# A change to a kernel

A Trainium2 kernel in Tile. Each change is traced through the code before it is run; then its result is given, and at the end why.

## The inputs

From the reference program:

~~~python
kernel_name = 'mk_macaron_d1_jaxref_r8_9a9d88'
~~~

The reference program's inputs, by name, type and shape:

~~~text
L0_attn_X: float32 [16, 256, 256]
L0_attn_Wq: float32 [256, 512]
L0_attn_Wk: float32 [256, 256]
L0_attn_Wv: float32 [256, 256]
L0_attn_Wo: float32 [512, 256]
L0_ffn_w_norm: float32 [256]
L0_ffn_w_router: float32 [256, 32]
L0_ffn_w_gate: float32 [32, 256, 176]
L0_ffn_w_up: float32 [32, 256, 176]
L0_ffn_w_down: float32 [32, 176, 256]
L0_ffn_sw_gate: float32 [256, 704]
L0_ffn_sw_up: float32 [256, 704]
L0_ffn_sw_down: float32 [704, 256]
L0_ffn_w_shared_gate: float32 [256, 1]
~~~

## The kernel

This version passes the check below.

~~~python
from contextlib import ExitStack
import numpy as np
import concourse.bass as bass
import concourse.tile as tile
from concourse import mybir
from concourse._compat import with_exitstack
F32 = mybir.dt.float32
BF16 = mybir.dt.bfloat16
I32 = mybir.dt.int32
AF = mybir.ActivationFunctionType
ALU = mybir.AluOpType
AX = mybir.AxisListType
PSUM = bass.MemoryType.PSUM
DRAM = bass.MemoryType.DRAM
P = 128
NB, T, C = 16, 256, 256
NTOK = NB * T
NT = NTOK // P
GT = 4
NG = NT // GT
GW = GT * P
NH, NKV, HD = 16, 8, 32
E, TOPK, F = 32, 4, 176
FH = F // 2
FS = 704
FC = [(0, 128), (128, 128), (256, 128), (384, 128), (512, 128), (640, 64)]
CAP = 128
LN_EPS = 1e-5
RMS_EPS = 1e-6
SOFTCAP = 50.0
QK_SCALE = 256.0 ** -0.5
TINY = float(np.finfo(np.float32).tiny)
XW = C + E
_COLS = {}
_n = 0
for _name, _w in [("ident", P), ("rot", P), ("cos", T), ("sin", T), ("triu", P), ("iota", CAP),
                  ("ustrict", NT), ("last", P), ("slot", 1), ("spare", 1), ("base", 1)]:
    _COLS[_name] = (_n, _w)
    _n += _w
NCONST = _n
def _constants():
    k = np.zeros((P, NCONST), np.float32)
    def put(name, value):
        o, w = _COLS[name]
        k[: value.shape[0], o : o + w] = value
    put("ident", np.eye(P))
    rot = np.zeros((P, P))
    for h in range(P // HD):
        for d in range(HD // 2):
            rot[h * HD + d + HD // 2, h * HD + d] = -1.0
            rot[h * HD + d, h * HD + d + HD // 2] = 1.0
    put("rot", rot)
    inv = (1.0 / np.float32(10000.0) ** (np.arange(0, HD, 2).astype(np.float32) / np.float32(HD))).astype(np.float32)
    freqs = np.arange(T, dtype=np.float32)[:, None] * inv[None, :]
    emb = np.concatenate([freqs, freqs], -1)
    put("cos", np.tile(np.cos(emb).T, (P // HD, 1)))
    put("sin", np.tile(np.sin(emb).T, (P // HD, 1)))
    put("triu", np.triu(np.ones((P, P))))
    put("iota", np.tile(np.arange(CAP) + 0.5, (P, 1)))
    put("ustrict", np.triu(np.ones((NT, NT)), 1))
    last = np.zeros((NT, P))
    last[NT - 1] = 1.0
    put("last", last)
    p = np.arange(P)[:, None]
    put("slot", p + 0.5)
    put("spare", p + NTOK - P)
    put("base", p * P)
    return k
@with_exitstack
def macaron_kernel(ctx: ExitStack, tc: tile.TileContext, X, Wq, Wk, Wv, Wo, w_norm, w_router, w_gate, w_up,
                   w_down, sw_gate, sw_up, sw_down, w_shared_gate, consts, out):
    nc = tc.nc
    xf = X.rearrange("b t c -> (b t) c")
    of = out.rearrange("b t c -> (b t) c")
    cpool = ctx.enter_context(tc.tile_pool(name="consts", bufs=1))
    dram = ctx.enter_context(tc.tile_pool(name="dram", bufs=1, space=DRAM))
    stat = ctx.enter_context(tc.tile_pool(name="stat", bufs=4))
    rows = ctx.enter_context(tc.tile_pool(name="rows", bufs=3))
    ps2 = ctx.enter_context(tc.tile_pool(name="ps2", bufs=2, space=PSUM))
    ps1 = ctx.enter_context(tc.tile_pool(name="ps1", bufs=2, space=PSUM))
    kc = cpool.tile([P, NCONST], F32, name="kc")
    nc.sync.dma_start(kc, consts)
    def const(name, parts=P):
        o, w = _COLS[name]
        return kc[:parts, o : o + w]
    ident, rot = const("ident"), const("rot")
    cosb = const("cos").unsqueeze(1).to_broadcast([P, 2, T])
    sinb = const("sin").unsqueeze(1).to_broadcast([P, 2, T])
    slot = const("slot")
    triu = cpool.tile([P, P], BF16, name="triu")
    nc.vector.tensor_copy(triu, const("triu"))
    zero = cpool.tile([P, XW], F32, name="zero")
    nc.gpsimd.memset(zero, 0.0)
    eps_ln = cpool.tile([P, 1], F32, name="eps_ln")
    nc.gpsimd.memset(eps_ln, LN_EPS)
    eps_rms = cpool.tile([P, 1], F32, name="eps_rms")
    nc.gpsimd.memset(eps_rms, RMS_EPS)
    wnorm = cpool.tile([P, C], F32, name="wnorm")
    nc.sync.dma_start(wnorm, w_norm.partition_broadcast(P))
    wr = cpool.tile([P, 2, E + 1], F32, name="wr")
    nc.sync.dma_start(wr[:, :, 0:E], w_router.rearrange("(c p) e -> p c e", p=P))
    nc.sync.dma_start(wr[:, :, E : E + 1], w_shared_gate.rearrange("(c p) e -> p c e", p=P))
    x = cpool.tile([P, NT, C], F32, name="x")
    for g in range(NG):
        nc.sync.dma_start(
            x[:, g * GT : (g + 1) * GT, :], xf[g * GW : (g + 1) * GW, :].rearrange("(t p) c -> p t c", p=P)
        )
    swg = cpool.tile([P, 2, FS], F32, name="swg")
    nc.sync.dma_start(swg, sw_gate.rearrange("(c p) f -> p c f", p=P))
    swu = cpool.tile([P, 2, FS], F32, name="swu")
    nc.sync.dma_start(swu, sw_up.rearrange("(c p) f -> p c f", p=P))
    swd = cpool.tile([P, len(FC), C], F32, name="swd")
    nc.sync.dma_start(swd[:, 0:5, :], sw_down[0:640, :].rearrange("(c p) d -> p c d", p=P))
    nc.sync.dma_start(swd[0:64, 5, :], sw_down[640:FS, :])
    wq = cpool.tile([P, 2, 2, 2, P], F32, name="wq")
    for c in range(2):
        for m in range(2):
            for s in range(2):
                nc.sync.dma_start(
                    wq[:, c, m, s].rearrange("p (i d) -> p i d", d=HD),
                    Wq[c * P : (c + 1) * P, m * 256 : (m + 1) * 256]
                    .rearrange("p (i s d) -> p s i d", s=2, d=HD)[:, s],
                )
    wk = cpool.tile([P, 2, C], F32, name="wk")
    nc.sync.dma_start(wk, Wk.rearrange("(c p) d -> p c d", p=P))
    wv = cpool.tile([P, 2, C], F32, name="wv")
    nc.sync.dma_start(wv, Wv.rearrange("(c p) d -> p c d", p=P))
    wo = cpool.tile([P, 2, 2, C], F32, name="wo")
    for m in range(2):
        for i in range(4):
            nc.sync.dma_start(
                wo[HD * i : HD * (i + 1), m],
                Wo.rearrange("(m i s d) c -> m i d s c", m=2, i=4, s=2)[m, i],
            )
    ones = cpool.tile([P, HD], F32, name="ones")
    nc.gpsimd.memset(ones, 1.0)
    xnT = cpool.tile([P, 2, NTOK], F32, name="xnT")
    mask = cpool.tile([P, E, NT], BF16, name="mask")
    gate = cpool.tile([P, NT], F32, name="gate")
    xtab, acc = [], []
    for n in range(2):
        xt_ = dram.tile([NTOK + CAP, XW], F32, name=f"xtab{n}")
        nc.sync.dma_start(xt_[NTOK:, :], zero)
        ac_ = dram.tile([NTOK + CAP, C], F32, name=f"acc{n}")
        r = (NTOK + CAP) // P
        nc.sync.dma_start(
            ac_.rearrange("(p r) d -> p r d", r=r), zero[:, 0:C].unsqueeze(1).to_broadcast([P, r, C])
        )
        xtab.append(xt_)
        acc.append(ac_)
    def moments(g):
        mv = stat.tile([P, GT, 2], F32, name="mv")
        for t in range(GT):
            st = stat.tile([P, 6], F32, name="st")
            nc.vector.bn_stats(st, x[:, g * GT + t, :])
            nc.vector.bn_aggr(mv[:, t, :], st)
        s1 = stat.tile([P, GT], F32, name="s1")
        nc.scalar.activation(s1, mv[:, :, 1], AF.Sqrt, bias=eps_ln)
        nc.vector.reciprocal(s1, s1)
        return mv, s1
    def route(n, g):
        mv, s1 = moments(g)
        s2 = stat.tile([P, GT], F32, name="s2")
        nc.vector.tensor_mul(s2, s1, s1)
        nc.vector.tensor_mul(s2, s2, mv[:, :, 1])
        nc.scalar.activation(s2, s2, AF.Sqrt, bias=eps_rms)
        nc.vector.reciprocal(s2, s2)
        xr = rows.tile([P, GT, XW], F32, name="xr", bufs=2)
        yield
        for t in range(GT):
            i = g * GT + t
            h = rows.tile([P, C], F32, name="h")
            nc.vector.tensor_scalar(h, x[:, i, :], mv[:, t, 0:1], s1[:, t : t + 1], ALU.subtract, ALU.mult)
            nc.vector.scalar_tensor_tensor(xr[:, t, 0:C], h, s2[:, t : t + 1], wnorm, ALU.mult, ALU.mult)
            nc.vector.scalar_tensor_tensor(x[:, i, :], h, 0.5, x[:, i, :], ALU.mult, ALU.add)
            pt = ps1.tile([P, 2, P], F32, tag="mm", name="pt")
            for c in range(2):
                nc.tensor.transpose(pt[:, c, :], xr[:, t, c * P : (c + 1) * P], ident)
            nc.scalar.copy(xnT[:, :, i * P : (i + 1) * P], pt)
            pl = ps1.tile([P, E + 1], F32, tag="mm", name="pl")
            for c in range(2):
                nc.tensor.matmul(
                    pl, lhsT=xnT[:, c, i * P : (i + 1) * P], rhs=wr[:, c, :], start=(c == 0), stop=(c == 1)
                )
            lg = stat.tile([P, E + 1], F32, name="lg")
            nc.vector.tensor_copy(lg, pl)
            nc.vector.tensor_copy(gate[:, i : i + 1], lg[:, E : E + 1])
            top = stat.tile([P, 8], F32, name="top")
            nc.vector.max(top, lg[:, 0:E])
            nmax = stat.tile([P, 1], F32, name="nmax")
            nc.vector.tensor_scalar_mul(nmax, top[:, 0:1], -1.0)
            ex = stat.tile([P, E], F32, name="ex")
            tot = stat.tile([P, 1], F32, name="tot")
            nc.scalar.activation(ex, lg[:, 0:E], AF.Exp, bias=nmax, accum_out=tot)
            nc.vector.reciprocal(tot, tot)
            pr = stat.tile([P, E + 4], F32, name="pr")
            nc.vector.memset(pr[:, E : E + 4], -1.0)
            nc.vector.tensor_scalar_mul(ex, ex, tot)
            nc.vector.scalar_tensor_tensor(pr[:, 0:E], ex, TINY, ex, ALU.is_ge, ALU.mult)
            nc.vector.max(top, pr[:, 0:E])
            nc.vector.memset(top[:, TOPK:8], -1.0)
            hit = stat.tile([P, E + 4], F32, name="hit")
            nc.vector.match_replace(hit, top, pr, 2.0)
            nc.vector.tensor_single_scalar(mask[:, :, i], hit[:, 0:E], 1.5, ALU.is_gt)
            nc.gpsimd.tensor_copy(xr[:, t, C:XW], pr[:, 0:E])
            yield
        nc.sync.dma_start(xtab[n][g * GW : (g + 1) * GW, :].rearrange("(t p) c -> p t c", p=P), xr)
    def slots(pool, idx):
        EG = 8
        iota = const("iota", NT).unsqueeze(1).to_broadcast([NT, EG, CAP])
        for q in range(E // EG):
            pc = ps2.tile([P, EG, P], F32, tag="big", name="pc")
            for e in range(EG):
                nc.tensor.matmul(pc[:NT, e, :], lhsT=mask[:, q * EG + e, :], rhs=triu, start=True, stop=True)
            cum = pool.tile([NT, EG, P + 1], F32, name="cum")
            nc.scalar.copy(cum[:, :, 0:P], pc[:NT])
            cnt = pool.tile([NT, EG], F32, name="cnt")
            nc.vector.tensor_copy(cnt, cum[:, :, P - 1])
            px = ps1.tile([P, EG], F32, tag="mm", name="px")
            nc.tensor.matmul(px[:NT, :], lhsT=const("ustrict", NT), rhs=cnt, start=True, stop=True)
            lo = pool.tile([NT, EG], F32, name="lo")
            nc.vector.tensor_copy(lo, px[:NT, :])
            hi = pool.tile([NT, EG], F32, name="hi")
            nc.vector.tensor_add(hi, lo, cnt)
            pn = ps1.tile([P, EG], F32, tag="mm", name="pn")
            nc.tensor.matmul(pn, lhsT=const("last", NT), rhs=hi, start=True, stop=True)
            empty = pool.tile([P, EG], F32, name="empty")
            nc.vector.tensor_scalar(empty, pn, slot, const("spare"), ALU.is_le, ALU.mult)
            nc.vector.tensor_add(cum[:, :, 0:P], cum[:, :, 0:P], lo.unsqueeze(2).to_broadcast([NT, EG, P]))
            nc.vector.tensor_copy(cum[:, :, P : P + 1], const("base", NT).unsqueeze(1).to_broadcast([NT, EG, 1]))
            sel = pool.tile([NT, EG, CAP], F32, name="sel")
            nc.vector.tensor_tensor(sel, iota, lo.unsqueeze(2).to_broadcast([NT, EG, CAP]), ALU.is_ge)
            past = pool.tile([NT, EG, CAP], F32, name="past")
            nc.vector.tensor_tensor(past, iota, hi.unsqueeze(2).to_broadcast([NT, EG, CAP]), ALU.is_ge)
            nc.gpsimd.tensor_sub(sel, sel, past)
            row = pool.tile([P, EG], F32, name="row")
            for e0 in range(0, EG, 3):
                ne = min(3, EG - e0)
                pa = ps1.tile([P, 3, P + 1], F32, tag="mm", name="pa")
                for e in range(ne):
                    nc.tensor.matmul(pa[:, e, :], lhsT=sel[:, e0 + e, :], rhs=cum[:, e0 + e, :], start=True, stop=True)
                le = pool.tile([P, 3, P], F32, name="le")
                nc.vector.tensor_single_scalar(le[:, :ne, :], pa[:, :ne, 0:P], slot, ALU.is_le)
                nc.vector.tensor_reduce(row[:, e0 : e0 + ne], le[:, :ne, :], AX.X, ALU.add)
                nc.vector.tensor_add(row[:, e0 : e0 + ne], row[:, e0 : e0 + ne], pa[:, :ne, P])
            nc.vector.tensor_add(idx[:, q * EG : (q + 1) * EG], row, empty)
    def shared(pool, g, sg):
        act = pool.tile([P, len(FC), GW], F32, name="act", bufs=2)
        cols = slice(g * GW, (g + 1) * GW)
        for k, (f0, fw) in enumerate(FC):
            pg = ps2.tile([P, 2, GW], F32, tag="big", name="pg")
            for s, w in enumerate((swg, swu)):
                for c in range(2):
                    nc.tensor.matmul(
                        pg[:fw, s, :], lhsT=w[:, c, f0 : f0 + fw], rhs=xnT[:, c, cols], start=(c == 0), stop=(c == 1)
                    )
            si = pool.tile([P, GW], F32, name="si", bufs=2)
            nc.scalar.activation(si[:fw, :], pg[:fw, 0, :], AF.Silu)
            nc.vector.tensor_mul(act[:fw, k, :], si[:fw, :], pg[:fw, 1, :])
        for t in range(GT):
            i = g * GT + t
            po = ps1.tile([P, C], F32, tag="mm", name="po")
            for k, (f0, fw) in enumerate(FC):
                nc.tensor.matmul(
                    po, lhsT=act[:fw, k, t * P : (t + 1) * P], rhs=swd[:fw, k, :], start=(k == 0),
                    stop=(k == len(FC) - 1),
                )
            nc.vector.scalar_tensor_tensor(x[:, i, :], po, sg[:, i : i + 1], x[:, i, :], ALU.mult, ALU.add)
    def expert(pool, n, e, idx):
        wgu = pool.tile([P, 2, 2, F], F32, name="wgu", bufs=4)
        nc.sync.dma_start(wgu[:, 0], w_gate[e].rearrange("(c p) f -> p c f", p=P))
        nc.sync.dma_start(wgu[:, 1], w_up[e].rearrange("(c p) f -> p c f", p=P))
        wd = pool.tile([FH, 2, C], F32, name="wd", bufs=4)
        nc.sync.dma_start(wd, w_down[e].rearrange("(c p) d -> p c d", p=FH))
        xg = pool.tile([P, XW], F32, name="xg", bufs=4)
        nc.gpsimd.indirect_dma_start(
            out=xg, out_offset=None, in_=xtab[n],
            in_offset=bass.IndirectOffsetOnAxis(ap=idx[:, e : e + 1], axis=0),
            bounds_check=NTOK + CAP - 1, oob_is_err=True,
        )
        pt = ps1.tile([P, 2, P], F32, tag="mm", name="pte")
        for c in range(2):
            nc.tensor.transpose(pt[:, c, :], xg[:, c * P : (c + 1) * P], ident)
        xgT = pool.tile([P, 2, P], F32, name="xgT", bufs=2)
        nc.scalar.copy(xgT, pt)
        pg = ps1.tile([P, 2, 2, P], F32, tag="aux", name="pge")
        for s in range(2):
            for k in range(2):
                for c in range(2):
                    nc.tensor.matmul(
                        pg[:FH, s, k, :], lhsT=wgu[:, s, c, k * FH : (k + 1) * FH], rhs=xgT[:, c, :],
                        start=(c == 0), stop=(c == 1),
                    )
        si = pool.tile([FH, 2, P], F32, name="sie", bufs=2)
        nc.scalar.activation(si, pg[:FH, 0], AF.Silu)
        nc.vector.tensor_mul(si, si, pg[:FH, 1])
        po = ps1.tile([P, C], F32, tag="aux", name="poe")
        for k in range(2):
            nc.tensor.matmul(po, lhsT=si[:, k, :], rhs=wd[:, k, :], start=(k == 0), stop=(k == 1))
        y = pool.tile([P, C], F32, name="y", bufs=3)
        nc.vector.tensor_scalar(y, po, xg[:, C + e : C + e + 1], 0.5, ALU.mult, ALU.mult)
        nc.gpsimd.indirect_dma_start(
            out=acc[n], out_offset=bass.IndirectOffsetOnAxis(ap=idx[:, e : e + 1], axis=0),
            in_=y, in_offset=None, bounds_check=NTOK + CAP - 1, oob_is_err=True, compute_op=ALU.add,
        )
    def experts_and_shared(n):
        with tc.tile_pool(name=f"ffn{n}", bufs=2) as pool:
            idx = pool.tile([P, E], I32, name="idx", bufs=1)
            sg = pool.tile([P, NT], F32, name="sg", bufs=1)
            with tc.tile_pool(name=f"slots{n}", bufs=1) as sp:
                slots(sp, idx)
            nc.scalar.activation(sg, gate, AF.Sigmoid)
            nc.vector.tensor_scalar_mul(sg, sg, 0.5)
            per = -(-E // (NG - 1))
            for g in range(NG):
                shared(pool, g, sg)
                for e in range(g * per, min(E, (g + 1) * per)):
                    expert(pool, n, e, idx)
    def add_experts(pool, n, g, bufs):
        a = pool.tile([P, GT, C], F32, name="a", bufs=bufs)
        nc.sync.dma_start(a, acc[n][g * GW : (g + 1) * GW, :].rearrange("(t p) c -> p t c", p=P))
        nc.gpsimd.tensor_add(x[:, g * GT : (g + 1) * GT, :], x[:, g * GT : (g + 1) * GT, :], a)
    def project(pool, g, made):
        add_experts(pool, 0, g, 1)
        mv, s1 = moments(g)
        hT = pool.tile([P, 2, GW], F32, name="hT", bufs=1)
        v = pool.tile([P, GT, NKV, HD], F32, name="v", bufs=2)
        qT = pool.tile([P, 2, 2, GW], F32, name="qT", bufs=2)
        kT = pool.tile([P, 2, GW], F32, name="kT", bufs=2)
        made.extend([qT, kT, v])
        yield
        for t in range(GT):
            h = rows.tile([P, C], F32, name="h")
            nc.vector.tensor_scalar(
                h, x[:, g * GT + t, :], mv[:, t, 0:1], s1[:, t : t + 1], ALU.subtract, ALU.mult
            )
            pt = ps1.tile([P, 2, P], F32, tag="mm", name="pta")
            for c in range(2):
                nc.tensor.transpose(pt[:, c, :], h[:, c * P : (c + 1) * P], ident)
            nc.vector.tensor_copy(hT[:, :, t * P : (t + 1) * P], pt)
            pv = ps1.tile([P, C], F32, tag="mm", name="pv")
            for c in range(2):
                nc.tensor.matmul(
                    pv, lhsT=hT[:, c, t * P : (t + 1) * P], rhs=wv[:, c, :], start=(c == 0), stop=(c == 1)
                )
            nc.vector.tensor_copy(v[:, t], pv.rearrange("p (h d) -> p h d", d=HD))
            yield
        for m in range(2):
            parts = [(kT[:, m, :], wk[:, :, m * P : (m + 1) * P])]
            parts += [(qT[:, m, s, :], wq[:, :, m, s, :]) for s in range(2)]
            for dst, weights in parts:
                pq = ps2.tile([P, 2, GW], F32, tag="big", name="pq")
                for c in range(2):
                    nc.tensor.matmul(
                        pq[:, 0, :], lhsT=weights[:, c, :], rhs=hT[:, c, :], start=(c == 0), stop=(c == 1)
                    )
                q0 = pool.tile([P, GW], F32, name="q0", bufs=2)
                nc.scalar.copy(q0, pq[:, 0, :])
                nc.tensor.matmul(pq[:, 1, :], lhsT=rot, rhs=q0, start=True, stop=True)
                qs = pool.tile([P, 2, T], F32, name="qs", bufs=2)
                nc.vector.tensor_mul(qs, pq[:, 1, :].rearrange("p (b t) -> p b t", t=T), sinb)
                qc = pool.tile([P, 2, T], F32, name="qc", bufs=2)
                nc.gpsimd.tensor_mul(qc, q0.rearrange("p (b t) -> p b t", t=T), cosb)
                nc.vector.tensor_add(dst.rearrange("p (b t) -> p b t", t=T), qs, qc)
                yield
    def attention(pool, g, qT, kT, v, others):
        def scores(b, m):
            t0 = b * T
            pa = pool.tile([P, 4, 2, T], F32, name="pa", bufs=2)
            pb = pool.tile([P, 4, 2, P], F32, name="pb", bufs=2)
            for dst, k0, w in ((pa, 0, T), (pb, P, P)):
                for i0 in (0, 2):
                    sc = ps2.tile([P, 2, 2 * T], F32, tag="big", name="sc")
                    for j in range(2):
                        r = slice(HD * (i0 + j), HD * (i0 + j + 1))
                        nc.tensor.matmul(
                            sc[:, j, 0 : 2 * w].rearrange("p (s t) -> p s t", s=2),
                            lhsT=kT[r, m, t0 + k0 : t0 + k0 + P], rhs=qT[r, m, :, t0 + T - w : t0 + T],
                            start=True, stop=True,
                        )
                    part = dst[:, i0 : i0 + 2].rearrange("p j s t -> p j (s t)")
                    nc.scalar.activation(part, sc[:, :, 0 : 2 * w], AF.Tanh, scale=QK_SCALE / SOFTCAP)
                    nc.scalar.activation(part, part, AF.Exp, scale=SOFTCAP)
                    diag = dst[:, i0 : i0 + 2, :, 0:P].rearrange("p j s t -> p (j s) t")
                    nc.gpsimd.affine_select(
                        out=diag, in_=diag, compare_op=ALU.is_ge, fill=0.0,
                        base=0, pattern=[[0, 4], [1, P]], channel_multiplier=-1,
                    )
            return pa, pb
        yT = [None]
        def values(b, m, pa, pb):
            if m == 0:
                yT[0] = pool.tile([P, 2, 2, T], F32, name="yT", bufs=2)
            y = ps1.tile([P, 2, T], F32, tag="aux", name="y")
            den = ps1.tile([P, 2, T], F32, tag="aux", name="den")
            for late in range(2):
                for dst in (y, den):
                    for i in range(4):
                        r = slice(HD * i, HD * (i + 1))
                        w = ones if dst is den else v[:, 2 * b + late, 4 * m + i, :]
                        if late:
                            nc.tensor.matmul(dst[r, :, P:T], lhsT=w, rhs=pb[:, i], start=False, stop=True)
                        else:
                            nc.tensor.matmul(dst[r], lhsT=w, rhs=pa[:, i], start=True, stop=False)
            dT = pool.tile([P, 2 * T // HD, HD], F32, name="dT", bufs=1)
            nc.vector.transpose(dT.rearrange("p n d -> p (n d)"), den.rearrange("p s t -> p (s t)"))
            rc = stat.tile([P, 2 * T // HD, 1], F32, name="rc")
            nc.vector.reciprocal(rc, dT[:, :, 0:1])
            rb = pool.tile([P, 2 * T // HD, HD], F32, name="rb", bufs=1)
            nc.vector.transpose(rb, rc.to_broadcast([P, 2 * T // HD, HD]))
            nc.vector.tensor_mul(
                yT[0][:, m].rearrange("p s t -> p (s t)"), y.rearrange("p s t -> p (s t)"),
                rb.rearrange("p n d -> p (n d)"),
            )
        def project_out(b):
            for qh in range(2):
                t = g * GT + 2 * b + qh
                po = ps1.tile([P, C], F32, tag="mm", name="poa")
                for c in range(4):
                    nc.tensor.matmul(
                        po, lhsT=yT[0][:, c // 2, c % 2, qh * P : (qh + 1) * P], rhs=wo[:, c // 2, c % 2, :],
                        start=(c == 0), stop=(c == 3),
                    )
                nc.vector.tensor_add(x[:, t, :], po, x[:, t, :])
        ahead = []
        units = [(b, m) for b in range(2) for m in range(2)]
        for u in units + [None]:
            if u is not None:
                ahead.append((u, scores(*u)))
            if len(ahead) > 1 or u is None:
                (b, m), pab = ahead.pop(0)
                values(b, m, *pab)
                if m == 1:
                    project_out(b)
            for work in others:
                for _ in range(4):
                    next(work, None)
        run(*others)
    def run(*works):
        for work in works:
            for _ in work:
                pass
    for g in range(NG):
        run(route(0, g))
    experts_and_shared(0)
    with tc.tile_pool(name="attn", bufs=1) as pool:
        made = []
        run(project(pool, 0, made))
        for g in range(NG):
            ready, made, others = made, [], []
            if g + 1 < NG:
                others.append(project(pool, g + 1, made))
            if g:
                others.append(route(1, g - 1))
            attention(pool, g, *ready, others)
        run(route(1, NG - 1))
    experts_and_shared(1)
    with tc.tile_pool(name="last", bufs=2) as pool:
        for g in range(NG):
            add_experts(pool, 1, g, 2)
            nc.sync.dma_start(
                of[g * GW : (g + 1) * GW, :].rearrange("(t p) c -> p t c", p=P), x[:, g * GT : (g + 1) * GT, :]
            )
_INS = ["L0_attn_X", "L0_attn_Wq", "L0_attn_Wk", "L0_attn_Wv", "L0_attn_Wo", "L0_ffn_w_norm", "L0_ffn_w_router",
        "L0_ffn_w_gate", "L0_ffn_w_up", "L0_ffn_w_down", "L0_ffn_sw_gate", "L0_ffn_sw_up", "L0_ffn_sw_down",
        "L0_ffn_w_shared_gate"]
def kernel(**inputs):
    import concourse.bacc as bacc
    from concourse.bass_utils import run_bass_kernel_spmd
    nc = bacc.Bacc("TRN2", target_bir_lowering=False, num_devices=1)
    arrays, args = {}, []
    given = {name: np.ascontiguousarray(inputs[name]) for name in _INS}
    given["constants"] = _constants()
    for name, a in given.items():
        arrays[f"in_{name}"] = a
        args.append(nc.dram_tensor(f"in_{name}", a.shape, mybir.dt.from_np(a.dtype), kind="ExternalInput").ap())
    args.append(nc.dram_tensor("out_0", (NB, T, C), F32, kind="ExternalOutput").ap())
    with tile.TileContext(nc) as tc:
        macaron_kernel(tc, *args)
    return run_bass_kernel_spmd(nc, [arrays], core_ids=[0]).results[0]["out_0"]
~~~

## The check

Each version is built for the chip and then run in the instruction-level simulator with its race detector on. The run must end, and the outputs must be finite and agree with the reference within bounds. A version can fail by a data race, a semaphore race, a deadlock, NaN or inf, wrong values, a read of memory that it has not written, or a refusal by the build. The simulator fills memory that was never written with NaN and refuses most reads of bytes that still belong to an earlier tile. Tile gives a tile its slot at its first write; tiles of one tag take their slots in the order in which the code first writes them, while other ready work may be reordered; a deadlock over slots is found when the kernel is built. The race detector takes semaphore waits and drains, with what follows from them, as order. Queue order serves between TensorE's matmuls and transposes, except in the row-tile case below; on another engine it does not order a compute instruction's write after an earlier compute instruction's read, whatever the distance. It also counts as data races, when nothing orders them, two engines on one PSUM bank and 32-partition quadrant, reads included; two matmuls from different row tiles of one tiling mode into one bank and quadrant; and two Pool instructions in which different Q7 cores both read or both write the same 16 partitions, the cores being counted from each operand's start partition. A wait on an engine's compute instruction covers its earlier compute instructions. Most reads of SBUF or PSUM bytes last written under another tensor's name are refused, padding included.

## Change 1, to the kernel above

~~~diff
--- before.py
+++ after.py
@@ -31,9 +31,10 @@
 QK_SCALE = 256.0 ** -0.5
 TINY = float(np.finfo(np.float32).tiny)
 XW = C + E
+AHEAD = 4000
 _COLS = {}
 _n = 0
-for _name, _w in [("ident", P), ("rot", P), ("cos", T), ("sin", T), ("triu", P), ("iota", CAP),
+for _name, _w in [("ident", P), ("cos", T), ("sin", T), ("triu", P), ("iota", CAP),
                   ("ustrict", NT), ("last", P), ("slot", 1), ("spare", 1), ("base", 1)]:
     _COLS[_name] = (_n, _w)
     _n += _w
@@ -44,17 +45,12 @@
         o, w = _COLS[name]
         k[: value.shape[0], o : o + w] = value
     put("ident", np.eye(P))
-    rot = np.zeros((P, P))
-    for h in range(P // HD):
-        for d in range(HD // 2):
-            rot[h * HD + d + HD // 2, h * HD + d] = -1.0
-            rot[h * HD + d, h * HD + d + HD // 2] = 1.0
-    put("rot", rot)
     inv = (1.0 / np.float32(10000.0) ** (np.arange(0, HD, 2).astype(np.float32) / np.float32(HD))).astype(np.float32)
     freqs = np.arange(T, dtype=np.float32)[:, None] * inv[None, :]
     emb = np.concatenate([freqs, freqs], -1)
     put("cos", np.tile(np.cos(emb).T, (P // HD, 1)))
-    put("sin", np.tile(np.sin(emb).T, (P // HD, 1)))
+    sign = np.where(np.arange(HD) < HD // 2, -1.0, 1.0)
+    put("sin", np.tile(np.sin(emb).T * sign[:, None], (P // HD, 1)))
     put("triu", np.triu(np.ones((P, P))))
     put("iota", np.tile(np.arange(CAP) + 0.5, (P, 1)))
     put("ustrict", np.triu(np.ones((NT, NT)), 1))
@@ -76,14 +72,14 @@
     dram = ctx.enter_context(tc.tile_pool(name="dram", bufs=1, space=DRAM))
     stat = ctx.enter_context(tc.tile_pool(name="stat", bufs=4))
     rows = ctx.enter_context(tc.tile_pool(name="rows", bufs=3))
-    ps2 = ctx.enter_context(tc.tile_pool(name="ps2", bufs=2, space=PSUM))
+    banks = [None]
     ps1 = ctx.enter_context(tc.tile_pool(name="ps1", bufs=2, space=PSUM))
     kc = cpool.tile([P, NCONST], F32, name="kc")
     nc.sync.dma_start(kc, consts)
     def const(name, parts=P):
         o, w = _COLS[name]
         return kc[:parts, o : o + w]
-    ident, rot = const("ident"), const("rot")
+    ident = const("ident")
     cosb = const("cos").unsqueeze(1).to_broadcast([P, 2, T])
     sinb = const("sin").unsqueeze(1).to_broadcast([P, 2, T])
     slot = const("slot")
@@ -209,7 +205,7 @@
         EG = 8
         iota = const("iota", NT).unsqueeze(1).to_broadcast([NT, EG, CAP])
         for q in range(E // EG):
-            pc = ps2.tile([P, EG, P], F32, tag="big", name="pc")
+            pc = banks[0].tile([P, EG, P], F32, tag="big", name="pc")
             for e in range(EG):
                 nc.tensor.matmul(pc[:NT, e, :], lhsT=mask[:, q * EG + e, :], rhs=triu, start=True, stop=True)
             cum = pool.tile([NT, EG, P + 1], F32, name="cum")
@@ -248,7 +244,7 @@
         act = pool.tile([P, len(FC), GW], F32, name="act", bufs=2)
         cols = slice(g * GW, (g + 1) * GW)
         for k, (f0, fw) in enumerate(FC):
-            pg = ps2.tile([P, 2, GW], F32, tag="big", name="pg")
+            pg = banks[0].tile([P, 2, GW], F32, tag="big", name="pg")
             for s, w in enumerate((swg, swu)):
                 for c in range(2):
                     nc.tensor.matmul(
@@ -304,7 +300,11 @@
             in_=y, in_offset=None, bounds_check=NTOK + CAP - 1, oob_is_err=True, compute_op=ALU.add,
         )
     def experts_and_shared(n):
-        with tc.tile_pool(name=f"ffn{n}", bufs=2) as pool:
+        with (
+            tc.tile_pool(name=f"ffn{n}", bufs=2) as pool,
+            tc.tile_pool(name=f"ps2{n}", bufs=2, space=PSUM, reuse_waits="tile") as ps2,
+        ):
+            banks[0] = ps2
             idx = pool.tile([P, E], I32, name="idx", bufs=1)
             sg = pool.tile([P, NT], F32, name="sg", bufs=1)
             with tc.tile_pool(name=f"slots{n}", bufs=1) as sp:
@@ -349,19 +349,17 @@
             parts = [(kT[:, m, :], wk[:, :, m * P : (m + 1) * P])]
             parts += [(qT[:, m, s, :], wq[:, :, m, s, :]) for s in range(2)]
             for dst, weights in parts:
-                pq = ps2.tile([P, 2, GW], F32, tag="big", name="pq")
+                pq = ps1.tile([P, GW], F32, tag="mm", name="pq")
                 for c in range(2):
-                    nc.tensor.matmul(
-                        pq[:, 0, :], lhsT=weights[:, c, :], rhs=hT[:, c, :], start=(c == 0), stop=(c == 1)
-                    )
-                q0 = pool.tile([P, GW], F32, name="q0", bufs=2)
-                nc.scalar.copy(q0, pq[:, 0, :])
-                nc.tensor.matmul(pq[:, 1, :], lhsT=rot, rhs=q0, start=True, stop=True)
+                    nc.tensor.matmul(pq, lhsT=weights[:, c, :], rhs=hT[:, c, :], start=(c == 0), stop=(c == 1))
                 qs = pool.tile([P, 2, T], F32, name="qs", bufs=2)
-                nc.vector.tensor_mul(qs, pq[:, 1, :].rearrange("p (b t) -> p b t", t=T), sinb)
+                nc.vector.stream_shuffle(
+                    qs.rearrange("p b t -> p (b t)"), pq, [(d + HD // 2) % HD for d in range(HD)]
+                )
                 qc = pool.tile([P, 2, T], F32, name="qc", bufs=2)
-                nc.gpsimd.tensor_mul(qc, q0.rearrange("p (b t) -> p b t", t=T), cosb)
-                nc.vector.tensor_add(dst.rearrange("p (b t) -> p b t", t=T), qs, qc)
+                nc.vector.tensor_mul(qc, pq.rearrange("p (b t) -> p b t", t=T), cosb)
+                nc.gpsimd.tensor_mul(qs, qs, sinb)
+                nc.gpsimd.tensor_add(dst.rearrange("p (b t) -> p b t", t=T), qs, qc)
                 yield
     def attention(pool, g, qT, kT, v, others):
         def scores(b, m):
@@ -369,22 +367,26 @@
             pa = pool.tile([P, 4, 2, T], F32, name="pa", bufs=2)
             pb = pool.tile([P, 4, 2, P], F32, name="pb", bufs=2)
             for dst, k0, w in ((pa, 0, T), (pb, P, P)):
-                for i0 in (0, 2):
-                    sc = ps2.tile([P, 2, 2 * T], F32, tag="big", name="sc")
-                    for j in range(2):
-                        r = slice(HD * (i0 + j), HD * (i0 + j + 1))
+                sc = psc.tile([P, 4, 2 * T], F32, tag="sc", name="sc")
+                with tc.high_priority(AHEAD):
+                    for i in range(4):
+                        r = slice(HD * i, HD * (i + 1))
                         nc.tensor.matmul(
-                            sc[:, j, 0 : 2 * w].rearrange("p (s t) -> p s t", s=2),
+                            sc[:, i, 0 : 2 * w].rearrange("p (s t) -> p s t", s=2),
                             lhsT=kT[r, m, t0 + k0 : t0 + k0 + P], rhs=qT[r, m, :, t0 + T - w : t0 + T],
                             start=True, stop=True,
                         )
-                    part = dst[:, i0 : i0 + 2].rearrange("p j s t -> p j (s t)")
-                    nc.scalar.activation(part, sc[:, :, 0 : 2 * w], AF.Tanh, scale=QK_SCALE / SOFTCAP)
+                n = 2 * T // w
+                for i0 in range(0, 4, n):
+                    part = dst[:, i0 : i0 + n].rearrange("p j s t -> p j (s t)")
+                    nc.scalar.activation(part, sc[:, i0 : i0 + n, 0 : 2 * w], AF.Tanh, scale=QK_SCALE / SOFTCAP)
+                for i0 in range(0, 4, n):
+                    part = dst[:, i0 : i0 + n].rearrange("p j s t -> p j (s t)")
                     nc.scalar.activation(part, part, AF.Exp, scale=SOFTCAP)
-                    diag = dst[:, i0 : i0 + 2, :, 0:P].rearrange("p j s t -> p (j s) t")
+                    diag = dst[:, i0 : i0 + n, :, 0:P].rearrange("p j s t -> p (j s) t")
                     nc.gpsimd.affine_select(
                         out=diag, in_=diag, compare_op=ALU.is_ge, fill=0.0,
-                        base=0, pattern=[[0, 4], [1, P]], channel_multiplier=-1,
+                        base=0, pattern=[[0, 2 * n], [1, P]], channel_multiplier=-1,
                     )
             return pa, pb
         yT = [None]
@@ -393,15 +395,19 @@
                 yT[0] = pool.tile([P, 2, 2, T], F32, name="yT", bufs=2)
             y = ps1.tile([P, 2, T], F32, tag="aux", name="y")
             den = ps1.tile([P, 2, T], F32, tag="aux", name="den")
-            for late in range(2):
-                for dst in (y, den):
-                    for i in range(4):
-                        r = slice(HD * i, HD * (i + 1))
-                        w = ones if dst is den else v[:, 2 * b + late, 4 * m + i, :]
-                        if late:
-                            nc.tensor.matmul(dst[r, :, P:T], lhsT=w, rhs=pb[:, i], start=False, stop=True)
-                        else:
-                            nc.tensor.matmul(dst[r], lhsT=w, rhs=pa[:, i], start=True, stop=False)
+            def product(dst, i, late):
+                r = slice(HD * i, HD * (i + 1))
+                w = ones if dst is den else v[:, 2 * b + late, 4 * m + i, :]
+                if late:
+                    return nc.tensor.matmul(dst[r, :, P:T], lhsT=w, rhs=pb[:, i], start=False, stop=True)
+                return nc.tensor.matmul(dst[r], lhsT=w, rhs=pa[:, i], start=True, stop=False)
+            with tc.high_priority(AHEAD):
+                for late in range(2):
+                    for dst in (y, den):
+                        lead = product(dst, 3, late)
+                        with tc.issue_after(lead.ins):
+                            for i in range(3):
+                                product(dst, i, late)
             dT = pool.tile([P, 2 * T // HD, HD], F32, name="dT", bufs=1)
             nc.vector.transpose(dT.rearrange("p n d -> p (n d)"), den.rearrange("p s t -> p (s t)"))
             rc = stat.tile([P, 2 * T // HD, 1], F32, name="rc")
@@ -443,7 +449,10 @@
     for g in range(NG):
         run(route(0, g))
     experts_and_shared(0)
-    with tc.tile_pool(name="attn", bufs=1) as pool:
+    with (
+        tc.tile_pool(name="attn", bufs=1) as pool,
+        tc.tile_pool(name="psc", bufs=1, space=PSUM, reuse_waits="tile") as psc,
+    ):
         made = []
         run(project(pool, 0, made))
         for g in range(NG):
~~~

### Trace

1. The diff, in order.
- `AHEAD = 4000`; `rot` leaves `_COLS` and `_constants`; `sin` gains a per-row sign.
- `ps2` becomes the holder `banks`; `rot` is no longer fetched.
- `slots` and `shared` take tag "big" from `banks[0]`.
- `experts_and_shared` opens PSUM pool `ps2{n}` with `reuse_waits="tile"`.
- `project`: `pq` is now `[P, GW]` in `ps1` tag "mm"; the rotation matmul becomes `stream_shuffle`; `q0` goes; the engines of the products change.
- `scores`: one `sc` of `[P, 4, 2*T]` from `psc`, `bufs=1`; four matmuls at high priority; all Tanh, then Exp and mask per group of n.
- `values`: the `i=3` product leads, with the others under `issue_after`.
- The attention scope opens `psc`.

2. Are names complete? The uses of `ps2` were `pc`, `pg`, `pq` and `sc`, and all four are moved. `rot` was read only in `project`. `banks[0] = ps2` runs before `slots` and `shared`. `psc` is bound in the enclosing function before `attention` is called, so the closure finds it. `n = 2 * T // w` is local to `scores`, which uses no outer `n`. Names close.

3. PSUM space. `ps1`: the largest "mm" tile is 512 fp32 = 2048 bytes (`pq`), with `pa` in `slots` at 3·129·4 = 1548; one bank each. Tags "mm" and "aux", two slots each, give 4 banks. `ps2{n}`: `pc` has 8·128·4 = 4096 bytes, `pg` 2·512·4 = 4096; two slots of two banks, 4 banks. `psc`: 4·512·4 = 8192 bytes, 4 banks, one slot. `ps2{n}` and `psc` never live together, so each phase holds exactly 8. SBUF shrinks by `q0` and by 128 columns of `kc`.

4. Does the shuffle compute the same rotation? The old product gave out[d] = -q[d+16] for d < 16 and out[d+16] = q[d]. The mask `(d + HD // 2) % HD` gives 16..31, 0..15 in each block of 32 partitions, which is one head. This permutation is its own inverse, so gather and scatter readings agree. The sign array is -1 for d < 16 and +1 above, multiplied into `np.sin(emb).T` of shape [32, 256] and tiled four times. Row 0 yields -sin·q[16], row 16 yields +sin·q[0]. Values agree.

5. Operand legality in `project`. `stream_shuffle` reads `pq` in PSUM on VectorE, 512 fp32, and writes SBUF; the Trainium skill's Vector engine page lists STREAM_SHUFFLE at 1× for PSUM operands too. `nc.vector.tensor_mul(qc, pq, cosb)` has one PSUM input and one SBUF input. The two `nc.gpsimd` operations touch only `qs`, `sinb`, `qc` and `dst`, all SBUF, so GpSimd never meets PSUM. `qs` is rewritten in place over the same elements, and every operand starts at partition 0, so the cores keep their own partitions.

6. Ordering in `project`. `qs`: DVE write, Pool read and write, Pool read. `qc`: DVE write, Pool read. `dst`: Pool write, later PE read. All are tile accesses, so Tile places the waits, the same-engine Pool pair included. The third trip reuses slot 0 of `qs` only after the first trip's Pool add. `pq` has only DVE readers, so no ACT/DVE pair meets on its bank.

7. Row tiles in `scores`. Matmul i uses `kT[r]` with r = 32i..32i+31, so its row tile is i. It writes `sc[:, i, 0 : 2 * w]`, starting at byte 2048·i. For w = 256 it fills bank i; for w = 128 it fills the first 1024 bytes of bank i, since the step over i remains 512 elements. Four row tiles, four banks, no sharing. On the next `sc`, bank i again sees row tile i, after Tanh has read the earlier tile. At the pool changes the banks pass between full-row and row-tile matmuls, with the reading engine's release in between.

8. Does a Tanh read unwritten PSUM? For w = 256, n = 2: i0 = 0 and 2 read `sc[:, i0:i0+2, 0:512]`, fully written. For w = 128, n = 4: i0 = 0 reads `sc[:, 0:4, 0:256]`, exactly what was written. `part` is [P, 2, 512] and [P, 4, 256], matching. The mask view has 2n rows of 128: 4 and 8, as in `pattern=[[0, 2 * n], [1, P]]`. The condition t - p ≥ 0 is unchanged.

9. Can the single `sc` slot deadlock? Its tiles run pa, pb, pa, pb. The second needs the two Tanh of the first, which need a `pa` buffer. With two `pa` slots, unit 2 needs the products in `values` of unit 0, written earlier and needing only the "aux" slots, freed by DVE. If high priority lifts unit 2's scores before `values(0)`, its Tanh waits for those products, which do not wait on `sc`. `pq` joins "mm" beside `poa`, `pl`, `pt` and `pv`; its release needs DVE, whose `qs` and `qc` slots need Pool, whose `dst` slot was last read by scores of the group before. Every dependence points to earlier code, so the cycle does not form.

10. `values`. Each product has K = 128 and output partitions 32i..32i+31: column tiles of one row span, `y` and `den` in separate banks. `start=True` clears only its own quadrant, per the Trainium skill's PSUM page, so leading with i = 3 clears nothing of i = 0..2. The late product for each i adds to columns 128..255 of both s after its own early one, by tile dependence and PE program order. `issue_after` adds edges from the lead to later instructions only, so no ring arises. DVE reads `den` and `y` after all eight.

11. `reuse_waits="tile"` and the body of `high_priority` are not printed; the verdict does not rest on guessing at them. The riskiest new access is the set of row-tiled writes into one four-bank `sc` reused with one slot; `sc[:, i, 0 : 2 * w]`, with i choosing the bank, closes it. No fault was found, so the forecast is that the version passes, with residual doubt on those two builder options.

Verdict before the run: it passes the check (chance of passing: 85 in 100).

### Result

The version passed the check. It also gave the right result on a Trainium2 chip.

## Why change 1 passed

A near version read memory that it had not written, or went out of bounds:

~~~text
RuntimeError: Attempt to read data for sbuf tensor qs_3387 (id: 654) accessed memory that's potentially conflicting with
  - wd_3018 (line 269, id: 602)
  - wd_3201 (line 269, id: 627)
~~~

From that version to this one:

~~~diff
--- before.py
+++ after.py
@@ -355,5 +355,5 @@
                 qs = pool.tile([P, 2, T], F32, name="qs", bufs=2)
                 nc.vector.stream_shuffle(
-                    pq, qs.rearrange("p b t -> p (b t)"), [(d + HD // 2) % HD for d in range(HD)]
+                    qs.rearrange("p b t -> p (b t)"), pq, [(d + HD // 2) % HD for d in range(HD)]
                 )
                 qc = pool.tile([P, 2, T], F32, name="qc", bufs=2)
~~~

The near version breaks at the new `nc.vector.stream_shuffle` in `project`. It replaces the `rot` matmul, and it is the only write of `qs` before `nc.gpsimd.tensor_mul(qs, qs, sinb)` reads it. The printed call gives `qs.rearrange("p b t -> p (b t)")` first and `pq` second. The destination comes first, so the shuffle reads `pq`, which the two matmuls filled, and fills all 512 columns of `qs`.

The near version differs in these two operands alone: `pq, qs.rearrange(...)`. The shuffle then takes `qs` as its source before anything has written it. The message names the reader's tensor, `qs_3387`, and the bytes' earlier owners, `wd_3018` and `wd_3201`. The name `wd` is the experts' tile in `experts_and_shared`, whose pool is closed before the pool "attn" opens; that `qs` took those freed bytes is likely. The deciding rule is the check's own: most reads of bytes that still belong to an earlier tile are refused, and the shuffle's read of `qs` is one of them.

The rest holds in the code. The mask swaps the 16-row halves of each 32-row head, the signed `sin` carries the minus, and `sc[:, i, 0 : 2 * w]` gives each row tile a bank of its own. The Trainium skill's Vector engine page lists STREAM_SHUFFLE with a PSUM operand at 1×.

The trace in hindsight. The forecast was right, and steps 5 and 6 decided it: the shuffle "reads `pq` in PSUM" and writes `qs`, then "DVE write, Pool read and write, Pool read". Step 4 supports the values.

Step 3 is false where it says "each phase holds exactly 8". Both `experts_and_shared` calls and the attention scope hold 8 banks; the first `route(0, g)` loop and the closing output loop hold only the 4 of `ps1`. The space finding stands.

Step 11 left open `reuse_waits="tile"` and the body of `high_priority`, neither printed. The passing run settles them for this kernel in the simulator, and the separate chip run gave the right result. Step 11 put the greatest risk in `sc`; the near version failed at the shuffle's operand order.

To carry over. Where a change replaces an operation that produced a tile with a new call such as `stream_shuffle`, check which operand is the destination, and that the tile read next is the one it writes.
